# Causal self-attention, grouped cross-attention and gated experts over eight batches

A Trainium2 kernel in raw Bass, and a series of changes to it. Each change is traced through the code, then its result is given.

The kernel runs three parts: `cross_products` prepares the cross-attention matrices, `self_attention` computes layer norm and causal attention, and `cross_attention_and_experts` finishes each 128-token tile. In `self_attention` a batch has 44 units in 22 pairs; PE scores, masks, transposes and weighs units, while `BESIDE` places the steps of the projection products in 11 early and 11 late lists, one list per pair. Matrix operands are split into high and low parts by ACT, DVE and Pool, and `product` sums three matmuls in PSUM. SP moves the split queries and keys into two alternating `stack` buffers and moves `x_res` in and out of DRAM. Counting semaphores such as `gemm_full`, `gemm_drained`, `stacked`, `score_full`, `y_summed` and `y_ready` order the engines.

## The inputs

The reference program's inputs, by name, type and shape:

~~~text
x: float32 [8, 512, 512]
ctx_1024: float32 [8, 64, 256]
mask_BxS2_bf1: bool [8, 64]
L0_attn_Wq: float32 [16, 512, 32]
L0_attn_bq: float32 [16, 32]
L0_attn_Wk: float32 [16, 512, 32]
L0_attn_bk: float32 [16, 32]
L0_attn_Wv: float32 [16, 512, 32]
L0_attn_bv: float32 [16, 32]
L0_attn_Wo: float32 [512, 512]
L0_attn_bo: float32 [512]
L0_xattn_Wq: float32 [512, 2048]
L0_xattn_Wk: float32 [256, 1024]
L0_xattn_Wv: float32 [256, 1024]
L0_xattn_Wo: float32 [2048, 512]
L0_ffn_A: float32 [8, 64, 512]
L0_ffn_Bw: float32 [8, 512, 64]
L0_ffn_Wg: float32 [8, 512]
~~~

## The kernel

This version passes the check below. Parts that the changes do not touch are left out, as marked.

~~~python
import concourse.bass as bass
from concourse import mybir
from concourse.alu_op_type import AluOpType as ALU
from contextlib import ExitStack
F32 = mybir.dt.float32
F32R = mybir.dt.float32r
F16 = mybir.dt.float16
BF16 = mybir.dt.bfloat16
U8 = mybir.dt.uint8
ACT = mybir.ActivationFunctionType
AX = mybir.AxisListType.X
P = 128
B, T, D = 8, 512, 512
TT = T // P
KT = D // P
H, HD = 16, D // 16
QUADS = H * HD // P
HQ = H // QUADS
XH, XG, XD = 16, 8, 128
S = 64
DC = 256
CT = DC // P
E, R = 8, 64
SCALING = 4.0
EPS = 1e-5
MASKED = -1e30
def raw(ap):
    return ap.bitcast(F32)
def product(nc, out, lhs, rhs, start, stop):
    pairs = [(lhs[0], rhs[0]), (lhs[0], rhs[1]), (lhs[1], rhs[0])]
    for n, (a, b) in enumerate(pairs):
        last = nc.tensor.matmul(out, a, b, start=start and n == 0, stop=stop and n == 2)
    return last
def wait_all(engine, *waits):
    values = [v if isinstance(v, int) else engine.snap(v) for _, v in waits]
    for (sem, _), v in zip(waits, values):
        engine.wait_ge(sem, v)
def cross_products(nc, w_group, ctx_t, m_dram, vw_dram, w_self, self_split, x, xn, ident, vw_out, vw_stored):
    HH = XH // XG
    BP = B // 2
    KV = 2 * CT * XD
    COLS = KV + 2 * HH * D
    USES, BANKS = 2 + HH * KT + BP * HH, 6
    assert USES % BANKS == 0
    BS = B * S
    with ExitStack() as ctx:
        def sb(name, shape, dt):
            return ctx.enter_context(nc.sbuf_tensor("c_" + name, shape, dt))
        def sem(name):
            return ctx.enter_context(nc.semaphore("c_" + name))
# ... lines 51 to 61 left out
        bank = [ctx.enter_context(nc.psum_tensor(f"c_bank{n}", [P, 512], F32)) for n in range(BANKS)]
# ... lines 63 to 76 left out
        def wslice(w, par, kind):
            if kind in "kv":
                at = 0 if kind == "k" else KV // 2
                return w[:, par, at:at + KV // 2].rearrange("p (t d) -> p t d", t=CT)
            at = KV + (HH * D if kind == "o" else 0)
            return w[:, par, at:at + HH * D].rearrange("p (h c) -> p h c", h=HH)
# ... lines 83 to 87 left out
            def load_self(k):
                sp.dma_start(ws_raw[:, k % 2, :], w_self[:, k, :]).then_inc(ws_loaded[k % 2], 16)
# ... lines 90 to 124 left out
            def low(n, par):
                pool.wait_ge(w_hi_ready, n + 1)
                nc.gpsimd.tensor_tensor(w_lo[:, par, :], w_raw[:, par, :], raw(w_hi[:, par, :]),
                                        ALU.subtract).then_inc(w_lo_ready, 1)
# ... lines 129 to 136 left out
        def _(act):
            def split_hi(pair, par):
                act.wait_ge(w_loaded[par], pair * 16 + 16)
                nc.scalar.activation(w_hi[:, par, :], w_raw[:, par, :], ACT.Copy).then_inc(w_hi_ready, 1)
            def group(pair, par, more, self_tile=None):
                n = pair * 2 + par
                for kv in range(2):
                    act.wait_ge(bank_full, n * USES + kv + 1)
                    nc.scalar.activation(kv_hi[:, par, kv, :], bank[kv][:, :], ACT.Copy,
                                         scale=XD ** -0.5 if kv == 0 else 1.0).then_inc(kv_hi_ready, 1)
                if more:
                    split_hi(pair + par, 1 - par)
# ... lines 149 to 163 left out
            def split_self(k):
                act.wait_ge(ws_loaded[k % 2], k // 2 * 16 + 16)
                nc.scalar.activation(ws_hi[:, k, 0:D], ws_raw[:, k % 2, 0:D], ACT.Copy, scale=HD ** -0.5).then_inc(ws_hi_ready, 1)
                nc.scalar.activation(ws_hi[:, k, D:], ws_raw[:, k % 2, D:], ACT.Copy).then_inc(ws_hi_ready, 1)
# ... lines 168 to 182 left out
            def split_self(k):
                dve.wait_ge(ws_hi_ready, 2 * k + 2)
                nc.vector.scalar_tensor_tensor(ws_lo[:, k, 0:D], ws_raw[:, k % 2, 0:D], HD ** -0.5, raw(ws_hi[:, k, 0:D]),
                                               ALU.mult, ALU.subtract).then_inc(ws_lo_ready, 1)
                nc.vector.tensor_tensor(ws_lo[:, k, D:], ws_raw[:, k % 2, D:], raw(ws_hi[:, k, D:]), ALU.subtract).then_inc(ws_lo_ready, 1)
# ... lines 188 to 229 left out
        def _(pe):
            pe.wait_ge(ctx_lo_ready, 1)
            def group(n, par, first):
# ... lines 233 to 236 left out
                def drained(u):
                    before, m = (u - BANKS, n) if u >= BANKS else (u - BANKS + USES, n - 1)
                    if u < BANKS and first:
                        return
                    if before < 2:
                        pe.wait_ge(kv_lo_ready, m * 2 + before + 1)
                    elif before < 2 + HH * KT:
                        pe.wait_ge((m_by_act, m_by_dve)[before % 2], m * 4 + (before - 2) // 2 + 1)
                    else:
                        pe.wait_ge((vw_by_act, vw_by_dve)[before % 2], m * 4 + (before - 2 - HH * KT) // 2 + 1)
                for kv, kind in enumerate("kv"):
                    drained(kv)
                    for t in range(CT):
                        last = product(nc, bank[kv][:, :], [wslice(w, par, kind)[:, t, :] for w in (w_hi, w_lo)],
                                       [c[:, t, :] for c in (c_hi, c_lo)], t == 0, t == CT - 1)
                    last.then_inc(bank_full, 1)
                pe.wait_ge(kv_lo_ready, n * 2 + 1)
                if first:
# ... lines 255 to 266 left out
            group(0, 0, True)
            group(1, 1, False)
            with pe.Fori(1, XG // 2) as i:
                group(i * 2, 0, False)
                group(i * 2 + 1, 1, False)
def units_of_batch():
    out = []
    for q in range(QUADS):
        for i in range(TT):
            step = max(1, TT // (i + 1)) if i < 2 else 1
            step = min(step, HQ)
            for j in range(0, HQ, step):
                out.append((q, i, list(range(j, j + step))))
    return out
STEPS = {"xt": 1, "yt": 1, "qk": KT, "v": 2 * KT, "o": KT}
TURNED_FROM = [2, 3, 9, 4]
LENGTH = {"xt": 2, "yt": 2, "qk": 3, "v": 1.5, "o": 3}
def beside_pairs(uses, pairs, front, length):
    out, filled = [[] for _ in range(pairs)], []
    rest = length - sum(LENGTH[kind] * STEPS[kind] for _, kind, _ in uses[:front])
    done, pair = 0, 0
    for at, (b, kind, n) in enumerate(uses):
        for k in range(STEPS[kind]):
            if at < front:
                pair = at
            else:
                pair = max(pair, front + int(done / rest * (pairs - front)), filled[at - 2] + 1 if at > 1 else 0)
                pair = max(pair, TURNED_FROM[n]) if kind == "yt" else pair
                done += LENGTH[kind]
            out[pair].append(((b, kind, n), k))
        filled.append(pair)
    return out
def self_attention(nc, x, self_split, bias_self, bo, x1_dram, xn, ident, vw_stored, m_dram, m_raw):
    UNITS = units_of_batch()
    NU = len(UNITS)
    PQ = NU // QUADS
    NP = NU // 2
    GROUPS = QUADS * TT
    V3 = 3 * HD
    WQ, WK, WV, WO = (n * D for n in range(4))
    ENDS = [q * TT + i if heads[-1] == HQ - 1 else None for q, i, heads in UNITS]
    AHEAD = [(0, "xt", k) for k in range(KT)] + [(0, *u) for u in (("qk", 0), ("qk", 1), ("v", 0), ("v", 1), ("qk", 2))]
    def early(b):
        ends = [(b - 1, "yt", 3)] + [(b - 1, "o", t) for t in range(TT)]
        return [(b, *u) for u in (("qk", 3), ("v", 2), ("v", 3), ("qk", 4), ("qk", 5))] + (ends if b else [])
    def late(b):
        more = b + 1 < B
        uses = [(b, "qk", 6), (b, "qk", 7)] + [(b + 1, "xt", k) for k in range(KT)] * more
        uses += [(b + 1, "qk", 0), (b + 1, "qk", 1)] * more + [(b, "yt", 0), (b, "yt", 1)]
        return uses + [(b + 1, "v", 0), (b + 1, "v", 1), (b + 1, "qk", 2)] * more + [(b, "yt", 2)]
    LAST = [(B - 1, "yt", 3)] + [(B - 1, "o", t) for t in range(TT)]
    def length(uses):
        return sum(LENGTH[kind] * STEPS[kind] for _, kind, _ in uses)
    BESIDE = [steps for b in range(B) for steps in (*beside_pairs(early(b), NP // 2, 1, length(early(1))),
                                                    *beside_pairs(late(b), NP // 2, 2, length(late(0))))]
    USES = AHEAD + [use for b in range(B) for use in early(b) + late(b)] + LAST
    NUMBER = {use: u for u, use in enumerate(USES)}
    FILLED = [[use for use, k in steps if k == STEPS[use[1]] - 1] for steps in BESIDE]
    def pairs_filling(use):
        return [g for g, uses in enumerate(FILLED) if use in uses][0]
    for b in range(B):
        assert all(2 * (pairs_filling((b, "qk", n)) + 2) >= b * NU + (n // 2 - 1) * PQ for n in (5, 7))
        assert all(pairs_filling((b, "v", n)) >= b * NP + 1 for n in (2, 3))
    with ExitStack() as ctx:
        def sb(name, shape, dt):
            return ctx.enter_context(nc.sbuf_tensor("a_" + name, shape, dt))
        def pb(name):
            return ctx.enter_context(nc.psum_tensor("a_" + name, [P, 512], F32))
        def sem(name):
            return ctx.enter_context(nc.semaphore("a_" + name))
        w_hi, w_lo = self_split
        bias = sb("bias", [P, 3, QUADS], F32)
        bias_q = sb("bias_q", [P, QUADS], F32)
        bo_all = sb("bo_all", [P, D], F32)
        ident_bf = sb("ident_bf", [P, P], BF16)
        causal = sb("causal", [P, P], F32)
        causal_bf = sb("causal_bf", [P, P], BF16)
        minus_half = sb("minus_half", [P, TT], F32)
        x_res = sb("x_res", [P, TT, D], F32)
# ... lines 346 to 353 left out
        Q_LO, Q_HI, K_HI, K_LO = range(4)
# ... lines 355 to 384 left out
        TAIL_BANK = {LAST[0]: turned[0], LAST[3]: score[0], LAST[4]: score[1]}
        for t in range(2):
            TAIL_BANK[LAST[1 + t]] = gemm[(NUMBER[B - 1, "yt", 2] + 1 + t) % 2]
        def bank_of(use):
            return TAIL_BANK[use] if use in TAIL_BANK else gemm[NUMBER[use] % 2]
        def drained(use):
            return NUMBER[use] + 1
        def values(u, part):
            half, pair = divmod(u, 2)
            return v[:, pair * 2:pair * 2 + 2, half * H // 2:(half + 1) * H // 2, part, :]
        def rest(u):
            return v_rest[:, u % 2, :].rearrange("p (t h d) -> p t h d", t=2, d=HD)
        def pair_units(g):
            return (2 * g, 2 * g + 1) if 0 <= g < B * NP else ()
        STACK_DMAS = 16 * 3 * HQ
        @block.sync
        def _(sp):
            def load_x(b):
                sp.dma_start(xn[:, :, :], x[b].rearrange("(t p) c -> p t c", p=P)).then_inc(x_loaded, 16)
            def stack_quad(b, q):
                sp.wait_ge(gemm_drained, drained((b, "qk", 2 * q + 1)))
                st = stack[q % 2]
                for j in range(HQ):
                    rows = slice(j * HD, (j + 1) * HD)
                    for r, (of_q, of_k) in enumerate([(Q_HI, K_HI), (Q_HI, K_LO), (Q_LO, K_HI)]):
                        sp.dma_start(raw(st[r * HD:(r + 1) * HD, :, j, :]),
                                     raw(qk[q % 2][rows, of_q:of_k + 1:of_k - of_q, :])).then_inc(stacked[q % 2], 16)
            def store_x1(b):
                for t in range(TT):
                    sp.wait_ge(gemm_drained, drained((b, "o", t)))
                    sp.dma_start(x1_dram[b, t * P:(t + 1) * P, :], x_res[:, t, :]).then_inc(x1_stored, 16)
            sp.dma_start(bias[:, :, :], bias_self).then_inc(small_loaded, 16)
            sp.dma_start(bo_all[:, :], bo.to_broadcast([P, D])).then_inc(small_loaded, 16)
            sp.wait_ge(gemm_drained, drained((0, "xt", KT - 1)))
            load_x(1)
            stack_quad(0, 0)
            for b in range(B):
                stack_quad(b, 1)
                stack_quad(b, 2)
                if b:
                    store_x1(b - 1)
                stack_quad(b, 3)
                if b:
                    sp.wait_ge(x1_stored, b * TT * 16)
                sp.dma_start(x_res[:, :, :], x[b].rearrange("(t p) c -> p t c", p=P)).then_inc(x_res_loaded, 16)
                if b + 2 < B:
                    sp.wait_ge(gemm_drained, drained((b + 1, "xt", KT - 1)))
                    load_x(b + 2)
                if b + 1 < B:
                    stack_quad(b + 1, 0)
            sp.wait_ge(vw_stored, XG * 64 + 64)
            sp.dma_start(m_raw, m_dram[0].rearrange("p g m -> p (g m)")).then_inc(m_loaded, 16)
            store_x1(B - 1)
            sp.wait_ge(m_loaded, 16)
            sp.wait_ge(x1_stored, B * TT * 16)
        @block.gpsimd
        def _(pool):
            nc.gpsimd.memset(causal[:, :], 0.0).then_inc(consts_pool, 1)
            nc.gpsimd.memset(minus_half[:, :], -0.5).then_inc(consts_pool, 1)
            pool.wait_ge(consts_pool, 2)
            nc.gpsimd.affine_select(out=causal[:, :], in_=causal[:, :], compare_op=ALU.is_ge, fill=MASKED,
                                    base=0, pattern=[[-1, P]], channel_multiplier=1).then_inc(consts_pool, 1)
            pool.wait_ge(small_loaded, 32)
            def reciprocal_deviation(b):
                pool.wait_ge(var_ready, b)
                nc.gpsimd.tensor_tensor(rstd[:, :], var_eps[:, :], minus_half[:, :], ALU.pow).then_inc(rstd_ready, 1)
            def values_third(b, u):
                pool.wait_ge(v2_ready, b * 4 + u + 1)
                nc.gpsimd.tensor_tensor(values(u, 2), rest(u), values(u, 1), ALU.subtract).then_inc(v_ready, 1)
            values_third(0, 0)
            values_third(0, 1)
            for b in range(B):
                for g in range(GROUPS):
                    q, i = divmod(g, TT)
                    pool.wait_ge(y_summed, b * GROUPS + g + 1)
                    nc.gpsimd.tensor_tensor(y[:, i, q * P:(q + 1) * P].rearrange("p (h d) -> p h d", h=HQ),
                                            y_sum[:, g % 2, :].rearrange("p (h d) -> p h d", h=HQ),
                                            y_rec[:, g % 2, :].unsqueeze(2).to_broadcast([P, HQ, HD]),
                                            ALU.mult).then_inc(y_ready, 1)
                    if g == 1:
                        values_third(b, 2)
                        values_third(b, 3)
                    if g == 2 and b + 1 < B:
                        reciprocal_deviation(b + 1)
                    if g == 2 * TT + 2:
                        pool.wait_ge(x_res_loaded, b * 16 + 16)
                        nc.gpsimd.tensor_tensor(x_res[:, :, :], x_res[:, :, :], bo_all[:, :].unsqueeze(1).to_broadcast([P, TT, D]),
                                                ALU.add).then_inc(x_res_ready, 1)
                    if g in (3 * TT + 1, 3 * TT + 2) and b + 1 < B:
                        values_third(b + 1, g - 3 * TT - 1)
        @block.scalar
        def _(act):
            def high_part(use):
                b, kind, n = use
                bank = bank_of(use)
                act.wait_ge(gemm_full, NUMBER[use] + 1)
                if kind == "xt":
                    nc.scalar.activation(xt_hi[:, n, :], bank[:, :], ACT.Copy).then_inc(xt_hi_ready, 1)
                elif kind == "yt":
                    nc.scalar.activation(yt_hi[:, n, :], bank[:, :], ACT.Identity, bias=bias[:, 2, n:n + 1]).then_inc(yt_hi_ready, 1)
                elif kind == "qk":
                    q, part = divmod(n, 2)
                    if part == 0 and b * 2 + q // 2:
                        act.wait_ge(stacked[q % 2], (b * 2 + q // 2) * STACK_DMAS)
                    nc.scalar.activation(qk[q % 2][:, (Q_HI, K_HI)[part], :], bank[:, :], ACT.Identity,
                                         bias=bias_q[:, q:q + 1] if part == 0 else bias[:, 1, q:q + 1]).then_inc(qk_hi_ready, 1)
                elif kind == "v":
                    nc.scalar.activation(values(n, 0), bank[:, :].rearrange("p (t h d) -> p t h d", t=2, d=HD),
                                         ACT.Copy).then_inc(v1_ready, 1)
            def values_second(use):
                act.wait_ge(gemm_drained, drained(use))
                nc.scalar.activation(values(use[2], 1), rest(use[2]), ACT.Copy).then_inc(v2_ready, 1)
            def exps(s):
                q, i, heads = UNITS[s % NU]
                width = (i + 1) * P
                act.wait_ge(max_ready, s + 1)
                for k, j in enumerate(heads):
                    c = (q * TT + i) * HQ + j
                    ins = nc.scalar.activation(probs[:, s % 2, k * width:(k + 1) * width],
                                               score[s % 2][:, k * width:(k + 1) * width], ACT.Exp,
                                               bias=neg_max[:, c:c + 1], accum_out=sums[:, c:c + 1])
                ins.then_inc(probs_ready, 1)
            def probs_hi(s):
                q, i, heads = UNITS[s % NU]
                width = (i + 1) * P * len(heads)
                act.wait_ge(turned_full, s + 1)
                nc.scalar.activation(pt_hi[:, s % 4, 0:width], turned[s % 2][:, 0:width], ACT.Copy).then_inc(pt_hi_ready, 1)
            for use in AHEAD:
                if use[1:] == ("qk", 0):
# ... lines 514 to 531 left out
        def _(dve):
            nc.vector.tensor_copy(ident_bf[:, :], ident[:, :]).then_inc(consts_ready, 1)
            dve.wait_ge(consts_pool, 3)
            nc.vector.tensor_copy(causal_bf[:, :], causal[:, :]).then_inc(consts_ready, 1)
            def ln_stats(b, t):
                dve.wait_ge(x_loaded, b * 16)
                nc.vector.bn_stats(stats[:, t, :], xn[:, t, :]).then_inc(stats_ready, 1)
            def ln_moments(b, t):
                dve.wait_ge(stats_ready, (b - 1) * TT + t + 1)
                nc.vector.memset(beat[:, t:t + 1], 0.0).then_inc(moments_ready, 1)
                nc.vector.bn_aggr(moments[:, t, :], stats[:, t, :]).then_inc(moments_ready, 1)
            def ln_variance(b):
                dve.wait_ge(moments_ready, 2 * TT * b)
                nc.vector.tensor_scalar(var_eps[:, :], moments[:, :, 1], EPS, None, ALU.add).then_inc(var_ready, 1)
            def ln_normalise(b, t):
                dve.wait_ge(rstd_ready, b)
                nc.vector.tensor_scalar(xn[:, t, :], xn[:, t, :], moments[:, t, 0:1], rstd[:, t:t + 1],
                                        ALU.subtract, ALU.mult).then_inc(xn_ready, 1)
            def low_part(use):
# ... lines 551 to 555 left out
                elif kind == "yt":
                    dve.wait_ge(yt_hi_ready, b * QUADS + n + 1)
                    ins = nc.vector.scalar_tensor_tensor(yt_lo[:, n, :], bank[:, :], bias[:, 2, n:n + 1], raw(yt_hi[:, n, :]),
                                                         ALU.add, ALU.subtract)
                elif kind == "qk":
                    q, part = divmod(n, 2)
                    dve.wait_ge(qk_hi_ready, (b * QUADS + q) * 2 + part + 1)
                    ins = nc.vector.scalar_tensor_tensor(qk[q % 2][:, (Q_LO, K_LO)[part], :], bank[:, :],
                                                         bias_q[:, q:q + 1] if part == 0 else bias[:, 1, q:q + 1],
# ... lines 565 to 577 left out
            def row_max(s):
                q, i, heads = UNITS[s % NU]
                width, k = (i + 1) * P, len(heads)
                c = (q * TT + i) * HQ + heads[0]
                dve.wait_ge(score_full, s + 1)
                nc.vector.tensor_reduce(neg_max[:, c:c + k], score[s % 2][:, 0:k * width].rearrange("p (h s) -> p h s", h=k),
                                        AX, ALU.max, negate=True).then_inc(max_ready, 1)
            def probs_lo(s):
                q, i, heads = UNITS[s % NU]
                width = (i + 1) * P * len(heads)
                dve.wait_ge(pt_hi_ready, s + 1)
                nc.vector.tensor_tensor(pt_lo[:, s % 4, 0:width], turned[s % 2][:, 0:width], pt_hi[:, s % 4, 0:width],
                                        ALU.subtract).then_inc(pt_ready, 1)
# ... lines 591 to 634 left out
        def _(pe):
            def step_of_product(use, k):
                b, kind, n = use
                u, out = NUMBER[use], bank_of(use)
                if k == 0:
                    if kind == "xt" and b:
                        pe.wait_ge(xn_ready, b * TT)
                    if kind == "yt":
                        pe.wait_ge(y_ready, b * GROUPS + (n + 1) * TT)
                    if u > 1 and use not in TAIL_BANK:
                        pe.wait_ge(gemm_drained, drained(USES[u - 2]))
                if kind in ("xt", "yt"):
                    for t in range(TT):
                        last = nc.tensor.transpose(out[:, t * P:(t + 1) * P], (xn if kind == "xt" else y)[:, t, n * P:(n + 1) * P],
                                                   ident[:, :])
                elif kind == "qk":
                    if n == 0:
                        pe.wait_ge(gemm_drained, drained((b, "xt", k)))
                    col = (WQ, WK)[n % 2] + n // 2 * P
                    last = product(nc, out[:, :], [w[:, k, col:col + P] for w in (w_hi, w_lo)],
                                   [xt[:, k, :] for xt in (xt_hi, xt_lo)], k == 0, k == KT - 1)
                elif kind == "v":
                    half, pair = divmod(n, 2)
                    t, k4 = divmod(k, KT)
                    col, tok = WV + half * D // 2, (pair * 2 + t) * P
                    last = product(nc, out[:, t * D // 2:(t + 1) * D // 2], [xt[:, k4, tok:tok + P] for xt in (xt_hi, xt_lo)],
                                   [w[:, k4, col:col + D // 2] for w in (w_hi, w_lo)], k4 == 0, k4 == KT - 1)
                else:
                    if n == 0 or use in LAST:
                        pe.wait_ge(gemm_drained, drained((b, "yt", k)))
                    last = product(nc, out[:, :], [yt[:, k, n * P:(n + 1) * P] for yt in (yt_hi, yt_lo)],
                                   [w[:, k, WO:WO + D] for w in (w_hi, w_lo)], k == 0, k == KT - 1)
                if k == STEPS[kind] - 1:
                    last.then_inc(gemm_full, 1)
            def whole_product(use):
                for k in range(STEPS[use[1]]):
                    step_of_product(use, k)
            def scores(s):
                b, n = divmod(s, NU)
                q, i, heads = UNITS[n]
                if n % PQ == 0:
                    pe.wait_ge(stacked[q % 2], (b * 2 + q // 2 + 1) * STACK_DMAS)
                if s > 1:
                    pe.wait_ge(probs_ready, s - 1)
                width = (i + 1) * P
                st = stack[q % 2]
                for k, j in enumerate(heads):
                    at = k * width
                    nc.tensor.matmul(score[s % 2][:, at:at + width], st[:, 0, j, i * P:(i + 1) * P], st[:, 1, j, 0:width],
                                     start=k == 0, stop=False)
            def mask(s):
                q, i, heads = UNITS[s % NU]
                width = (i + 1) * P
                for k in range(len(heads)):
                    at = k * width
                    last = nc.tensor.matmul(score[s % 2][:, at + i * P:at + width], ident_bf[:, :], causal_bf[:, :],
                                            start=False, stop=k == len(heads) - 1)
                last.then_inc(score_full, 1)
            def turn(s):
                q, i, heads = UNITS[s % NU]
                pe.wait_ge(probs_ready, s + 1)
                if s > 1:
                    pe.wait_ge(pt_ready, s - 1)
                for c in range((i + 1) * len(heads)):
                    last = nc.tensor.transpose(turned[s % 2][:, c * P:(c + 1) * P], probs[:, s % 2, c * P:(c + 1) * P],
                                               ident[:, :])
                last.then_inc(turned_full, 1)
            def weigh(s):
                b, n = divmod(s, NU)
                q, i, heads = UNITS[n]
                g = q * TT + i
                pe.wait_ge(pt_ready, s + 1)
                if heads[0] == 0:
                    if b * GROUPS + g > 1:
                        pe.wait_ge(y_summed, b * GROUPS + g - 1)
# ... lines 710 to 720 left out
                if ENDS[n] is not None:
                    last.then_inc(y_full, 1)
            for use in AHEAD:
                whole_product(use)
# ... lines 725 to 740 left out
            for s in pair_units(B * NP - 1):
                weigh(s)
            pe.wait_ge(gemm_drained, drained((B - 1, "yt", 2)))
            for use in LAST[1:]:
                for k in range(KT - 1):
# ... lines 746 to 749 left out
def cross_attention_and_experts(nc, x1_dram, m_raw, m_dram, vw_dram, mask, w_experts, w_gate, out):
    HS = XH * S
    HALF = XG // 2
    PAIRS = HS // P
    MW = XG * KT * 2 * S
    assert MW == XG * D and MW == KT * 2 * D
    def neighbour(b, t, d):
        bb, tt = b + (t + d) // TT, (t + d) % TT
        if isinstance(b, int) and not 0 <= bb < B:
            return None
        return bb, tt, bb * TT + tt
    with ExitStack() as ctx:
        def sb(name, shape, dt):
            return ctx.enter_context(nc.sbuf_tensor("b_" + name, shape, dt))
        def pb(name, shape=(P, 512)):
            return ctx.enter_context(nc.psum_tensor("b_" + name, list(shape), F32))
        def sem(name):
            return ctx.enter_context(nc.semaphore("b_" + name))
# ... lines 768 to 813 left out
        CHUNKS = 4
        MC = MW // CHUNKS
        m_lo_by_pool, m_lo_by_dve = sem("m_lo_by_pool"), sem("m_lo_by_dve")
        vw_loaded, vw_hi_ready = sem("vw_loaded"), sem("vw_hi_ready")
        M_BESIDE = ((), (0,), (1, 2), (3,))
        VW_POOL, VW_DVE = (0, 2, 3), (1,)
# ... lines 820 to 835 left out
        GATE_STEPS = 6
# ... lines 837 to 849 left out
        def is_tile(b):
            return not (isinstance(b, int) and b >= B)
        def chunk(c):
            return slice(c * MC, (c + 1) * MC)
        def m_lo_count(b):
            return b * CHUNKS + 2
        @block.sync
        def _(sp):
            def load_x1(tile):
                b, t, _ = tile
                sp.dma_start(x1[:, t, :], x1_dram[bass.ds(b, 1), t * P:(t + 1) * P, :].rearrange("b p c -> p (b c)")).then_inc(x1_loaded[t], 16)
            def load_m(b):
                sp.dma_start(m_raw[:, :], m_dram[bass.ds(b, 1)].rearrange("b p g m -> p (b g m)")).then_inc(m_loaded, 16)
            def load_vw(b):
                sp.dma_start(vw_raw[:, :], vw_dram[bass.ds(b, 1)].rearrange("b p g m -> p (b g m)")).then_inc(vw_loaded, 16)
            def step(b, t, par):
# ... lines 866 to 871 left out
                if t == 1 and is_tile(b) and is_tile(b + 1):
# ... lines 873 to 875 left out
                    else:
                        wait_all(sp, (vw_lo_by_pool, (b + 1) * len(VW_POOL)), (vw_lo_by_dve, (b + 1) * len(VW_DVE)))
                    load_vw(b + 1)
                if ahead and done:
# ... lines 880 to 887 left out
            load_x1((0, 1, 1))
            sp.dma_start(mask_u8[:, :], mask.to_broadcast([P, B * S])).then_inc(small_loaded, 16)
            load_vw(0)
            load_x1((0, 2, 2))
            load_x1((0, 3, 3))
            sp.dma_start(wg_raw[:, :, :], w_gate).then_inc(wg_loaded, 16)
            sp.wait_ge(vw_lo_by_pool, len(VW_POOL))
            sp.wait_ge(vw_lo_by_dve, len(VW_DVE))
            sp.dma_start(vw_raw[:, :].rearrange("p (k w) -> p k w", k=KT), w_experts).then_inc(we_loaded, 16)
            run(sp, step)
# ... lines 898 to 900 left out
        def _(pool):
            def deviation(k, n):
                pool.wait_ge(var_ready[k], n + 1)
                nc.gpsimd.tensor_tensor(ln[k][3][:, :], ln[k][2][:, :], minus_half[:, :], ALU.pow).then_inc(rstd_ready[k], 1)
            def m_low(b, c, par):
                pool.wait_ge(m_hi_ready, b * CHUNKS + c + 1)
                nc.gpsimd.tensor_tensor(m_lo[par][:, chunk(c)], m_raw[:, chunk(c)], raw(m_hi[par][:, chunk(c)]), ALU.subtract)\
                    .then_inc(m_lo_by_pool, 1)
            def vw_low(b, c):
                pool.wait_ge(vw_hi_ready, b * CHUNKS + c + 1)
                nc.gpsimd.tensor_tensor(vw_lo[:, chunk(c)], vw_raw[:, chunk(c)], raw(vw_hi[:, chunk(c)]), ALU.subtract)\
                    .then_inc(vw_lo_by_pool, 1)
            def we_low(k):
                pool.wait_ge(we_hi_ready, k + 1)
                nc.gpsimd.tensor_tensor(we_lo[:, k, :], vw_raw[:, chunk(k)], raw(we_hi[:, k, :]), ALU.subtract).then_inc(we_lo_by_pool, 1)
            def step(b, t, par):
# ... lines 917 to 925 left out
                if is_tile(b):
                    n = b * TT + t
                    pool.wait_ge(scale_ready, n + 1)
                    nc.gpsimd.tensor_tensor(probs[:, :, :], probs[:, :, :], row_scale[:, :].unsqueeze(2).to_broadcast([P, XH, S]),
                                            ALU.mult).then_inc(probs_ready, 1)
                if done:
                    deviation(3, done[2])
# ... lines 933 to 955 left out
        def _(act):
            def copy_hi(dst, src, full, count, ready):
                act.wait_ge(full, count)
                nc.scalar.activation(dst, src, ACT.Copy).then_inc(ready, 1)
            def split_m(b, c, par):
                if c == 0 and not (isinstance(b, int) and b == 0):
                    act.wait_ge(m_loaded, b * 16)
                    if not (isinstance(b, int) and b == 1):
                        act.wait_ge(score_full, (b - 1) * TT)
                nc.scalar.activation(m_hi[par][:, chunk(c)], m_raw[:, chunk(c)], ACT.Copy).then_inc(m_hi_ready, 1)
            def split_vw(b, c):
                if c == 0:
                    act.wait_ge(vw_loaded, b * 16 + 16)
                if not (isinstance(b, int) and b == 0):
                    act.wait_ge(attended_full, (b * TT - 1) * CHUNKS + c + 1)
                nc.scalar.activation(vw_hi[:, chunk(c)], vw_raw[:, chunk(c)], ACT.Copy).then_inc(vw_hi_ready, 1)
            def flat(ap):
                return ap[:, :, :].rearrange("p k w -> p (k w)")
# ... lines 974 to 1024 left out
        def _(dve):
            def low(dst, psum, hi, hi_ready, count, ready):
                dve.wait_ge(hi_ready, count)
                nc.vector.tensor_tensor(dst, psum, raw(hi), ALU.subtract).then_inc(ready, 1)
            def flat(ap):
                return ap[:, :, :].rearrange("p k w -> p (k w)")
# ... lines 1031 to 1038 left out
            def normalise(k, src, n):
                _, moments, _, rstd, xn = ln[k]
                dve.wait_ge(rstd_ready[k], n + 1)
                nc.vector.tensor_scalar(xn[:, :], src, moments[:, 0:1], rstd[:, :], ALU.subtract, ALU.mult).then_inc(xn_ready[k], 1)
            def layernorm2_moments(tile):
                b, t, n = tile
                dve.wait_ge(x1_loaded[t], b * 16 + 16)
                layernorm_moments(2, x1[:, t, :], n)
            def choose_expert(n, t):
# ... lines 1048 to 1051 left out
                dve.wait_ge(gate_step, s + 1)
                nc.vector.tensor_reduce(gate_negmax[:, :], logits[:, :], AX, ALU.max, negate=True).then_inc(gate_max_ready, 1)
                dve.wait_ge(gate_exp_ready, n + 1)
                nc.vector.tensor_reduce(gate_top[:, :], gate_exp[:, :], AX, ALU.max).then_inc(gate_step, 1)
                nc.vector.reciprocal(gate_inv[:, :], gate_sum[:, :]).then_inc(gate_step, 1)
                dve.wait_ge(gate_step, s + 3)
# ... lines 1058 to 1060 left out
                dve.wait_ge(gate_step, s + 4)
                nc.vector.tensor_reduce(gate_best[:, :], gate_rank[:, :], AX, ALU.max).then_inc(gate_step, 1)
                dve.wait_ge(gate_step, s + 5)
                nc.vector.tensor_scalar(gate_one[:, :], gate_rank[:, :], gate_best[:, :], None, ALU.is_equal).then_inc(gate_step, 1)
                dve.wait_ge(gate_step, s + 6)
            def m_low(c):
                dve.wait_ge(m_hi_ready, c + 1)
                nc.vector.tensor_tensor(m_lo[0][:, chunk(c)], m_raw[:, chunk(c)], raw(m_hi[0][:, chunk(c)]), ALU.subtract)\
                    .then_inc(m_lo_by_dve, 1)
            def vw_low(b, c):
                dve.wait_ge(vw_hi_ready, b * CHUNKS + c + 1)
                nc.vector.tensor_tensor(vw_lo[:, chunk(c)], vw_raw[:, chunk(c)], raw(vw_hi[:, chunk(c)]), ALU.subtract)\
                    .then_inc(vw_lo_by_dve, 1)
            def we_low(k):
                dve.wait_ge(we_hi_ready, k + 1)
                nc.vector.tensor_tensor(we_lo[:, k, :], vw_raw[:, chunk(k)], raw(we_hi[:, k, :]), ALU.subtract).then_inc(we_lo_by_dve, 1)
            def step(b, t, par):
# ... lines 1078 to 1092 left out
                if here is not None:
                    dve.wait_ge(score_full, here + 1)
                    s = score[:, :, :].rearrange("p a (h s) -> p (a h) s", s=S)
                    nc.vector.tensor_tensor(probs[:, :, :], s, mask_add[:, bass.ds(b, 1), :].to_broadcast([P, XH, S]),
                                            ALU.add).then_inc(masked, 1)
                    dve.wait_ge(masked, here + 1)
                    nc.vector.tensor_reduce(row_max[:, :], probs[:, :, :], AX, ALU.max).then_inc(max_ready, 1)
                    dve.wait_ge(max_ready, here + 1)
                    nc.vector.tensor_tensor(probs[:, :, :], probs[:, :, :], row_max[:, :].unsqueeze(2).to_broadcast([P, XH, S]),
# ... lines 1102 to 1152 left out
            nc.vector.tensor_scalar(mask_add[:, :, :], mask_f[:, :].rearrange("p (b s) -> p b s", b=B), 1.0, -MASKED,
                                    ALU.subtract, ALU.mult).then_inc(consts_ready, 1)
            nc.vector.tensor_reduce(any_key[:, :], mask_f[:, :].rearrange("p (b s) -> p b s", b=B), AX, ALU.max).then_inc(consts_ready, 1)
            dve.wait_ge(consts_ready, 3)
            for c in VW_DVE:
# ... lines 1158 to 1160 left out
        def _(pe):
            def transpose_tile(bank, src, width, ready, count, full):
                pe.wait_ge(ready, count)
                for k in range(width):
                    last = nc.tensor.transpose(bank[:, k * P:(k + 1) * P], src(k), ident[:, :])
                last.then_inc(full, 1)
            def view_m(m, half, k):
                return m[:, :].rearrange("p (g k w) -> p g k w", g=XG, k=KT)[:, half * HALF:(half + 1) * HALF, k, :]
            def turn_ahead(tile):
                transpose_tile(turn[0], lambda k: ln[2][4][:, k * P:(k + 1) * P], KT, xn_ready[2], tile[2] + 1, xt2_full)
            def make_scores(b, t, n, par):
# ... lines 1172 to 1178 left out
                for half in range(2):
                    o = score[:, half, :]
                    for k in range(KT):
                        last = product(nc, o, [x[:, k, :] for x in (xt2_hi, xt2_lo)],
                                       [view_m(m[par], half, k) for m in (m_hi, m_lo)], k == 0, k == KT - 1)
                last.then_inc(score_full, 1)
            def step(b, t, par):
                done, gated, made_tile, ahead, before = (neighbour(b, t, d) for d in (-1, -2, -3, 1, -4))
# ... lines 1187 to 1202 left out
                if done:
# ... lines 1204 to 1207 left out
                    for g in range(PAIRS):
                        c, first = divmod(g, PAIRS // CHUNKS)
                        if dt_ == 0 and first == 0:
                            if c in VW_DVE:
                                pe.wait_ge(vw_lo_by_dve, db * len(VW_DVE) + VW_DVE.index(c) + 1)
                            else:
                                pe.wait_ge(vw_lo_by_pool, db * len(VW_POOL) + VW_POOL.index(c) + 1)
                        last = product(nc, summed[:, :], [p[:, g, :] for p in (pt_hi, pt_lo)],
                                       [w[:, g * D:(g + 1) * D] for w in (vw_hi, vw_lo)], g == 0, g == PAIRS - 1)
                        if first == PAIRS // CHUNKS - 1:
                            last.then_inc(attended_full, 1)
                if made_tile:
                    transpose_tile(turn[1], lambda k: hidden[:, k * P:(k + 1) * P], KT, hidden_ready, made_tile[2] + 1, ht_full)
# ... lines 1221 to 1224 left out
                if gated:
# ... lines 1226 to 1233 left out
                    for k in range(KT):
                        nc.tensor.matmul(gate[:, 0:2 * E], xt3_hi[:, k, :], wg[:, k, :, :].rearrange("p h e -> p (h e)"),
                                         start=k == 0, stop=False)
                        last = nc.tensor.matmul(gate[:, 0:E], xt3_lo[:, k, :], wg[:, k, 0, :], start=False, stop=k == KT - 1)
                    last.then_inc(gate_full, 1)
                    for k in range(KT):
                        last = product(nc, hid[:, :], [x[:, k, :] for x in (xt3_hi, xt3_lo)],
                                       [w[:, k, 0:D] for w in (we_hi, we_lo)], k == 0, k == KT - 1)
                    last.then_inc(hid_full, 1)
                if made_tile:
                    n = made_tile[2]
# ... lines 1245 to 1249 left out
                    for k in range(KT):
                        last = product(nc, summed[:, :], [h[:, k, :] for h in (ht_hi, ht_lo)],
                                       [w[:, k, D:2 * D] for w in (we_hi, we_lo)], k == 0, k == KT - 1)
                    last.then_inc(made_full, 1)
            pe.wait_ge(consts_pool, 3)
            turn_ahead((0, 0, 0))
            run(pe, step)
def build(nc, x, mask, w_group, ctx_t, w_self, bias_self, bo, w_experts, w_gate, out):
    m_dram = nc.dram_tensor("m_dram", [B, P, XG, KT * 2 * S], F32, kind="Internal").ap()
    vw_dram = nc.dram_tensor("vw_dram", [B, P, XG, D], F32, kind="Internal").ap()
    x1_dram = nc.dram_tensor("x1_dram", [B, T, D], F32, kind="Internal").ap()
    with ExitStack() as ctx:
        shared = ctx.enter_context(nc.sbuf_tensor("shared", [P, XG * D], F32))
        vw_stored = ctx.enter_context(nc.semaphore("vw_stored"))
        with ExitStack() as inner:
            self_split = [inner.enter_context(nc.sbuf_tensor(f"w_self_{n}", [P, KT, 4 * D], F32R)) for n in ("hi", "lo")]
            xn = inner.enter_context(nc.sbuf_tensor("xn", [P, TT, D], F32))
            ident = inner.enter_context(nc.sbuf_tensor("ident", [P, P], F32))
# ... lines 1268 to 1271 left out
def kernel(x, ctx_1024, mask_BxS2_bf1, L0_attn_Wq, L0_attn_bq, L0_attn_Wk, L0_attn_bk, L0_attn_Wv, L0_attn_bv, L0_attn_Wo,
# ... lines 1273 to 1276 left out
    def rows(a):
        return a.reshape(-1, P, a.shape[-1]).transpose(1, 0, 2)
# ... lines 1279 to 1294 left out
    aps = {k: nc.dram_tensor(k + "_dram", a.shape, mybir.dt.from_np(a.dtype), kind="ExternalInput").ap() for k, a in arrays.items()}
    out = nc.dram_tensor("out_dram", [B, T, D], F32, kind="ExternalOutput").ap()
# ... lines 1297 to 1300 left out
~~~

## The check

Each version is built for the chip and then run in the instruction-level simulator with its race detector on. The run must end, and the outputs must be finite and agree with the reference within bounds. A version can fail by a data race (a PSUM bank conflict among them), a semaphore race, a deadlock, NaN or inf, wrong values, a read of memory that it has not written, or a refusal by the build. The simulator fills memory that was never written with NaN and refuses most reads of bytes that still belong to an earlier tile.

## Change 1, to the kernel above

~~~diff
--- before.py
+++ after.py
@@ -279,7 +279,6 @@
                 out.append((q, i, list(range(j, j + step))))
     return out
 STEPS = {"xt": 1, "yt": 1, "qk": KT, "v": 2 * KT, "o": KT}
-TURNED_FROM = [2, 3, 9, 4]
 LENGTH = {"xt": 2, "yt": 2, "qk": 3, "v": 1.5, "o": 3}
 def beside_pairs(uses, pairs, front, length):
     out, filled = [[] for _ in range(pairs)], []
@@ -291,7 +290,6 @@
                 pair = at
             else:
                 pair = max(pair, front + int(done / rest * (pairs - front)), filled[at - 2] + 1 if at > 1 else 0)
-                pair = max(pair, TURNED_FROM[n]) if kind == "yt" else pair
                 done += LENGTH[kind]
             out[pair].append(((b, kind, n), k))
         filled.append(pair)
~~~

The change deletes TURNED_FROM and the floor it set on the pair in which a "yt" use is placed by beside_pairs. Two things are to be checked: whether in late(B - 1), which lacks the next batch's uses, each "yt" step's y_ready wait follows on PE the weigh calls it depends on, and whether ("yt", 3) in early(b) still follows the last weigh of batch b - 1.

In `late(B - 1)` `more` is False, which leaves ("qk", 6), ("qk", 7) and three "yt" uses. With front 2, `rest` is 98 - 24 = 74. The two products take lists 0 and 1, and ("yt", 0) and ("yt", 1) take list 2. For ("yt", 2), `int(4 / 74 * 9)` is 0 and `filled[2] + 1` is 3. List 3 of the late half is pair 14 of batch 7, units 28 and 29.

That step waits for `y_ready` at 7 * 16 + 12 = 124. The 124th increment is Pool's multiply for g = 11, which needs `y_summed` 124, and that group ends when weigh(32) raises `y_full`. Unit 32 is in pair 16. The closing `for s in pair_units(B * NP - 1):` weighs a pair after its own list, so even weigh(28), the end of g = 10, lies ahead. PE waits for Pool, Pool for sums, and the sums for weigh calls behind PE's wait.

("yt", 3) in `early(b)` has `done` 48 and lands in list 1 + int(48 / 98 * 10) = 5, past batch b - 1's last weigh. That place holds.

Verdict: it deadlocks.

Result: the version deadlocked.

~~~text
DeadlockException: Deadlock detected!
simulate(): machine quiescent with 29 timeline(s) still parked — deadlock:
  core 0 I-1498: parked on SemWait { wait: SyncWait { sync_type: semaphore, id: 139, ant_name: Some("a_gemm_drained"), wait_mode: sem_ge_imm, wait_value: Some(189), wait_reg: None }, receive_overhead_ns: 0 }
  core 0 I-15041: parked on SemWait { wait: SyncWait { sync_type: semaphore, id: 155, ant_name: Some("a_y_ready"), wait_mode: sem_ge_imm, wait_value: Some(124), wait_reg: None }, receive_overhead_ns: 12 }
  core 0 I-15397: parked on DeviceAcquire { device: Engine { engine: Pool, component: WAIT_STAGE }, role: OTHER, parts: DeviceParts { mask: 65535, mode: 0 } }
[cut]
~~~

## Change 2, to the kernel above

This one passes the check and is taken as given; a later change starts from it.

~~~diff
--- before.py
+++ after.py
@@ -307,25 +307,25 @@
     ENDS = [q * TT + i if heads[-1] == HQ - 1 else None for q, i, heads in UNITS]
     AHEAD = [(0, "xt", k) for k in range(KT)] + [(0, *u) for u in (("qk", 0), ("qk", 1), ("v", 0), ("v", 1), ("qk", 2))]
     def early(b):
-        ends = [(b - 1, "yt", 3)] + [(b - 1, "o", t) for t in range(TT)]
-        return [(b, *u) for u in (("qk", 3), ("v", 2), ("v", 3), ("qk", 4), ("qk", 5))] + (ends if b else [])
+        uses = [(b, *u) for u in (("qk", 3), ("v", 2), ("v", 3), ("qk", 4), ("qk", 5))] + [(b - 1, "yt", 3)] * (b > 0)
+        return uses + [(b, "qk", 6), (b, "qk", 7)] + [(b - 1, "o", 0)] * (b > 0)
     def late(b):
-        more = b + 1 < B
-        uses = [(b, "qk", 6), (b, "qk", 7)] + [(b + 1, "xt", k) for k in range(KT)] * more
-        uses += [(b + 1, "qk", 0), (b + 1, "qk", 1)] * more + [(b, "yt", 0), (b, "yt", 1)]
-        return uses + [(b + 1, "v", 0), (b + 1, "v", 1), (b + 1, "qk", 2)] * more + [(b, "yt", 2)]
+        uses = [(b + 1, "xt", 0)] * (b + 1 < B)
+        for t in range(1, TT):
+            uses += [(b - 1, "o", t)] * (b > 0) + [(b + 1, "xt", t)] * (b + 1 < B)
+        uses += [(b + 1, "qk", 0), (b + 1, "qk", 1)] * (b + 1 < B) + [(b, "yt", 0), (b, "yt", 1)]
+        return uses + [(b + 1, "v", 0), (b + 1, "v", 1), (b + 1, "qk", 2)] * (b + 1 < B) + [(b, "yt", 2)]
     LAST = [(B - 1, "yt", 3)] + [(B - 1, "o", t) for t in range(TT)]
     def length(uses):
         return sum(LENGTH[kind] * STEPS[kind] for _, kind, _ in uses)
     BESIDE = [steps for b in range(B) for steps in (*beside_pairs(early(b), NP // 2, 1, length(early(1))),
-                                                    *beside_pairs(late(b), NP // 2, 2, length(late(0))))]
+                                                    *beside_pairs(late(b), NP // 2, 0, length(late(1))))]
     USES = AHEAD + [use for b in range(B) for use in early(b) + late(b)] + LAST
     NUMBER = {use: u for u, use in enumerate(USES)}
     FILLED = [[use for use, k in steps if k == STEPS[use[1]] - 1] for steps in BESIDE]
     def pairs_filling(use):
         return [g for g, uses in enumerate(FILLED) if use in uses][0]
     for b in range(B):
-        assert all(2 * (pairs_filling((b, "qk", n)) + 2) >= b * NU + (n // 2 - 1) * PQ for n in (5, 7))
         assert all(pairs_filling((b, "v", n)) >= b * NP + 1 for n in (2, 3))
     with ExitStack() as ctx:
         def sb(name, shape, dt):
@@ -403,14 +403,16 @@
                 sp.dma_start(xn[:, :, :], x[b].rearrange("(t p) c -> p t c", p=P)).then_inc(x_loaded, 16)
             def stack_quad(b, q):
                 sp.wait_ge(gemm_drained, drained((b, "qk", 2 * q + 1)))
+                if b * QUADS + q > 1:
+                    sp.wait_ge(score_full, b * NU + (q - 1) * PQ)
                 st = stack[q % 2]
                 for j in range(HQ):
                     rows = slice(j * HD, (j + 1) * HD)
                     for r, (of_q, of_k) in enumerate([(Q_HI, K_HI), (Q_HI, K_LO), (Q_LO, K_HI)]):
                         sp.dma_start(raw(st[r * HD:(r + 1) * HD, :, j, :]),
                                      raw(qk[q % 2][rows, of_q:of_k + 1:of_k - of_q, :])).then_inc(stacked[q % 2], 16)
-            def store_x1(b):
-                for t in range(TT):
+            def store_x1(b, tiles):
+                for t in tiles:
                     sp.wait_ge(gemm_drained, drained((b, "o", t)))
                     sp.dma_start(x1_dram[b, t * P:(t + 1) * P, :], x_res[:, t, :]).then_inc(x1_stored, 16)
             sp.dma_start(bias[:, :, :], bias_self).then_inc(small_loaded, 16)
@@ -421,10 +423,9 @@
             for b in range(B):
                 stack_quad(b, 1)
                 stack_quad(b, 2)
-                if b:
-                    store_x1(b - 1)
                 stack_quad(b, 3)
                 if b:
+                    store_x1(b - 1, range(TT))
                     sp.wait_ge(x1_stored, b * TT * 16)
                 sp.dma_start(x_res[:, :, :], x[b].rearrange("(t p) c -> p t c", p=P)).then_inc(x_res_loaded, 16)
                 if b + 2 < B:
@@ -434,7 +435,7 @@
                     stack_quad(b + 1, 0)
             sp.wait_ge(vw_stored, XG * 64 + 64)
             sp.dma_start(m_raw, m_dram[0].rearrange("p g m -> p (g m)")).then_inc(m_loaded, 16)
-            store_x1(B - 1)
+            store_x1(B - 1, range(TT))
             sp.wait_ge(m_loaded, 16)
             sp.wait_ge(x1_stored, B * TT * 16)
         @block.gpsimd
@@ -466,7 +467,7 @@
                         values_third(b, 3)
                     if g == 2 and b + 1 < B:
                         reciprocal_deviation(b + 1)
-                    if g == 2 * TT + 2:
+                    if g == 3 * TT:
                         pool.wait_ge(x_res_loaded, b * 16 + 16)
                         nc.gpsimd.tensor_tensor(x_res[:, :, :], x_res[:, :, :], bo_all[:, :].unsqueeze(1).to_broadcast([P, TT, D]),
                                                 ALU.add).then_inc(x_res_ready, 1)
@@ -669,6 +670,15 @@
             def whole_product(use):
                 for k in range(STEPS[use[1]]):
                     step_of_product(use, k)
+            def mask(s):
+                q, i, heads = UNITS[s % NU]
+                width = (i + 1) * P
+                if s > 1:
+                    pe.wait_ge(probs_ready, s - 1)
+                for k in range(len(heads)):
+                    at = k * width
+                    nc.tensor.matmul(score[s % 2][:, at + i * P:at + width], ident_bf[:, :], causal_bf[:, :],
+                                     start=k == 0, stop=False)
             def scores(s):
                 b, n = divmod(s, NU)
                 q, i, heads = UNITS[n]
~~~

## Change 3, on top of change 2

This one passes the check and is taken as given; a later change starts from it.

~~~diff
--- before.py
+++ after.py
@@ -670,15 +670,6 @@
             def whole_product(use):
                 for k in range(STEPS[use[1]]):
                     step_of_product(use, k)
-            def mask(s):
-                q, i, heads = UNITS[s % NU]
-                width = (i + 1) * P
-                if s > 1:
-                    pe.wait_ge(probs_ready, s - 1)
-                for k in range(len(heads)):
-                    at = k * width
-                    nc.tensor.matmul(score[s % 2][:, at + i * P:at + width], ident_bf[:, :], causal_bf[:, :],
-                                     start=k == 0, stop=False)
             def scores(s):
                 b, n = divmod(s, NU)
                 q, i, heads = UNITS[n]
~~~

## Change 4, on top of change 3

~~~diff
--- before.py
+++ after.py
@@ -307,14 +307,13 @@
     ENDS = [q * TT + i if heads[-1] == HQ - 1 else None for q, i, heads in UNITS]
     AHEAD = [(0, "xt", k) for k in range(KT)] + [(0, *u) for u in (("qk", 0), ("qk", 1), ("v", 0), ("v", 1), ("qk", 2))]
     def early(b):
-        uses = [(b, *u) for u in (("qk", 3), ("v", 2), ("v", 3), ("qk", 4), ("qk", 5))] + [(b - 1, "yt", 3)] * (b > 0)
-        return uses + [(b, "qk", 6), (b, "qk", 7)] + [(b - 1, "o", 0)] * (b > 0)
+        ends = [(b - 1, "yt", 3)] + [(b - 1, "o", t) for t in range(TT)]
+        return [(b, *u) for u in (("qk", 3), ("v", 2), ("v", 3), ("qk", 4), ("qk", 5))] + (ends if b else [])
     def late(b):
-        uses = [(b + 1, "xt", 0)] * (b + 1 < B)
-        for t in range(1, TT):
-            uses += [(b - 1, "o", t)] * (b > 0) + [(b + 1, "xt", t)] * (b + 1 < B)
-        uses += [(b + 1, "qk", 0), (b + 1, "qk", 1)] * (b + 1 < B) + [(b, "yt", 0), (b, "yt", 1)]
-        return uses + [(b + 1, "v", 0), (b + 1, "v", 1), (b + 1, "qk", 2)] * (b + 1 < B) + [(b, "yt", 2)]
+        more = b + 1 < B
+        uses = [(b, "qk", 6), (b, "qk", 7)] + [(b + 1, "xt", k) for k in range(KT)] * more
+        uses += [(b + 1, "qk", 0), (b + 1, "qk", 1)] * more + [(b, "yt", 0), (b, "yt", 1)]
+        return uses + [(b + 1, "v", 0), (b + 1, "v", 1), (b + 1, "qk", 2)] * more + [(b, "yt", 2)]
     LAST = [(B - 1, "yt", 3)] + [(B - 1, "o", t) for t in range(TT)]
     def length(uses):
         return sum(LENGTH[kind] * STEPS[kind] for _, kind, _ in uses)
~~~

The change restores the kernel's former early(b) and late(b) and keeps front 0 for late, stack_quad's score_full wait and the later store_x1. Two things are to be checked: whether ("qk", 7), now spread by beside_pairs, is filled and stacked before scores needs quad 3, and whether store_x1 behind stack_quad(b, 3) lets x_res_loaded arrive without a circular wait with gpsimd at g == 3 * TT.

`late(b)` again begins with ("qk", 6) and ("qk", 7); with front 0, `rest` is 98 over 11 lists. The steps of ("qk", 7) have `done` 12, 15, 18 and 21, so they go to lists 1, 1, 2 and 2 and fill in pair 13. stack_quad(b, 3) waits for that drain and for `score_full` 44b + 22, which unit 21 in pair 10 supplies. `scores` asks for quad 3 at unit 33, in pair 16, so the product and its 12 DMAs have their place before that wait, and quad 1's reads are over.

The four "o" uses of batch b - 1 are in `early(b)`, the last filled in list 10, ahead of ("qk", 7). Once SP passes stack_quad(b, 3), `store_x1` needs no further PE step, and the `x1_stored` wait for b * 64 covers all stores before `x_res` is reloaded. Pool waits for that load at g == 12, after its multiply for g = 12. ("yt", 0) to ("yt", 2) need only 4, 8 and 12 multiplies of this batch. The later multiplies serve DVE's sums from g = 15 on and, with `x_res_ready`, batch b's ("yt", 3) and "o" uses in `early(b + 1)` or `LAST`, all behind what SP's load waits for, so no circle forms.

Verdict: it passes the check.

Result: the version passed the check.

## Change 5, to the kernel above

~~~diff
--- before.py
+++ after.py
@@ -279,11 +279,10 @@
                 out.append((q, i, list(range(j, j + step))))
     return out
 STEPS = {"xt": 1, "yt": 1, "qk": KT, "v": 2 * KT, "o": KT}
-TURNED_FROM = [2, 3, 9, 4]
 LENGTH = {"xt": 2, "yt": 2, "qk": 3, "v": 1.5, "o": 3}
-def beside_pairs(uses, pairs, front, length):
+def beside_pairs(uses, pairs, front):
     out, filled = [[] for _ in range(pairs)], []
-    rest = length - sum(LENGTH[kind] * STEPS[kind] for _, kind, _ in uses[:front])
+    rest = sum(LENGTH[kind] * STEPS[kind] for _, kind, _ in uses[front:])
     done, pair = 0, 0
     for at, (b, kind, n) in enumerate(uses):
         for k in range(STEPS[kind]):
@@ -291,7 +290,6 @@
                 pair = at
             else:
                 pair = max(pair, front + int(done / rest * (pairs - front)), filled[at - 2] + 1 if at > 1 else 0)
-                pair = max(pair, TURNED_FROM[n]) if kind == "yt" else pair
                 done += LENGTH[kind]
             out[pair].append(((b, kind, n), k))
         filled.append(pair)
@@ -315,10 +313,7 @@
         uses += [(b + 1, "qk", 0), (b + 1, "qk", 1)] * more + [(b, "yt", 0), (b, "yt", 1)]
         return uses + [(b + 1, "v", 0), (b + 1, "v", 1), (b + 1, "qk", 2)] * more + [(b, "yt", 2)]
     LAST = [(B - 1, "yt", 3)] + [(B - 1, "o", t) for t in range(TT)]
-    def length(uses):
-        return sum(LENGTH[kind] * STEPS[kind] for _, kind, _ in uses)
-    BESIDE = [steps for b in range(B) for steps in (*beside_pairs(early(b), NP // 2, 1, length(early(1))),
-                                                    *beside_pairs(late(b), NP // 2, 2, length(late(0))))]
+    BESIDE = [steps for b in range(B) for steps in (*beside_pairs(early(b), NP // 2, 1), *beside_pairs(late(b), NP // 2, 2))]
     USES = AHEAD + [use for b in range(B) for use in early(b) + late(b)] + LAST
     NUMBER = {use: u for u, use in enumerate(USES)}
     FILLED = [[use for use, k in steps if k == STEPS[use[1]] - 1] for steps in BESIDE]
~~~

The change removes TURNED_FROM and the length argument, so beside_pairs spreads each batch's own uses over all its pairs. Two things are to be checked: whether ("qk", 5) in early(0) is filled and stacked before PE reaches the scores that wait on stacked[0] for quad 2, and whether ("yt", 2) in late(B - 1) is placed after the weigh calls behind its y_ready wait.

`early(0)` has no `ends`, so after ("qk", 3) `rest` is 4 * 12 = 48 over ten lists. The steps of ("qk", 5) have `done` 36, 39, 42 and 45 and go to lists 8, 9, 9 and 10; only the last raises `gemm_full`. Quad 2 starts at unit 22, in pair 11. `stack_quad` has no wait on readers of `stack[q % 2]`; the assert stands for it by counting `2 * (pairs_filling((b, "qk", n)) + 2)` units as scored when a list fills a product. So scores(22) precedes the last step of list 10 on PE.

scores(22) waits for `stacked[0]` at 2 * 192 = 384, and stack_quad(0, 0) gave 192. The rest needs stack_quad(0, 2), which waits for `gemm_drained` 14: ("qk", 5) is use 13, after nine AHEAD uses and four early ones. PE waits for SP, SP for DVE's drain, and the drain for a step behind PE's wait.

In `late(B - 1)` `rest` is 6, and ("yt", 2) goes to list 2 + int(4 / 6 * 9) = 8, pair 19, past unit 32 in pair 16. That place holds but is never reached.

Verdict: it deadlocks.

Result: the version deadlocked.

~~~text
DeadlockException: Deadlock detected!
simulate(): machine quiescent with 40 timeline(s) still parked — deadlock:
  core 0 I-1023: parked on SemWait { wait: SyncWait { sync_type: semaphore, id: 139, ant_name: Some("a_gemm_drained"), wait_mode: sem_ge_imm, wait_value: Some(14), wait_reg: None }, receive_overhead_ns: 0 }
  core 0 I-1541: parked on SemWait { wait: SyncWait { sync_type: semaphore, id: 154, ant_name: Some("a_y_summed"), wait_mode: sem_ge_imm, wait_value: Some(8), wait_reg: None }, receive_overhead_ns: 35 }
  core 0 I-1543: parked on DeviceAcquire { device: Engine { engine: Pool, component: WAIT_STAGE }, role: OTHER, parts: DeviceParts { mask: 65535, mode: 0 } }
  core 0 I-1545: parked on DeviceAcquire { device: Engine { engine: Pool, component: WAIT_STAGE }, role: OTHER, parts: DeviceParts { mask: 65535, mode: 0 } }
[cut]
~~~

## Change 6, to the kernel above

~~~diff
--- before.py
+++ after.py
@@ -279,11 +279,10 @@
                 out.append((q, i, list(range(j, j + step))))
     return out
 STEPS = {"xt": 1, "yt": 1, "qk": KT, "v": 2 * KT, "o": KT}
-TURNED_FROM = [2, 3, 9, 4]
 LENGTH = {"xt": 2, "yt": 2, "qk": 3, "v": 1.5, "o": 3}
-def beside_pairs(uses, pairs, front, length):
+def beside_pairs(uses, pairs, front):
     out, filled = [[] for _ in range(pairs)], []
-    rest = length - sum(LENGTH[kind] * STEPS[kind] for _, kind, _ in uses[:front])
+    rest = sum(LENGTH[kind] * STEPS[kind] for _, kind, _ in uses[front:])
     done, pair = 0, 0
     for at, (b, kind, n) in enumerate(uses):
         for k in range(STEPS[kind]):
@@ -291,7 +290,6 @@
                 pair = at
             else:
                 pair = max(pair, front + int(done / rest * (pairs - front)), filled[at - 2] + 1 if at > 1 else 0)
-                pair = max(pair, TURNED_FROM[n]) if kind == "yt" else pair
                 done += LENGTH[kind]
             out[pair].append(((b, kind, n), k))
         filled.append(pair)
@@ -315,10 +313,7 @@
         uses += [(b + 1, "qk", 0), (b + 1, "qk", 1)] * more + [(b, "yt", 0), (b, "yt", 1)]
         return uses + [(b + 1, "v", 0), (b + 1, "v", 1), (b + 1, "qk", 2)] * more + [(b, "yt", 2)]
     LAST = [(B - 1, "yt", 3)] + [(B - 1, "o", t) for t in range(TT)]
-    def length(uses):
-        return sum(LENGTH[kind] * STEPS[kind] for _, kind, _ in uses)
-    BESIDE = [steps for b in range(B) for steps in (*beside_pairs(early(b), NP // 2, 1, length(early(1))),
-                                                    *beside_pairs(late(b), NP // 2, 2, length(late(0))))]
+    BESIDE = [steps for b in range(B) for steps in (*beside_pairs(early(b), NP // 2, 1), *beside_pairs(late(b), NP // 2, 2))]
     USES = AHEAD + [use for b in range(B) for use in early(b) + late(b)] + LAST
     NUMBER = {use: u for u, use in enumerate(USES)}
     FILLED = [[use for use, k in steps if k == STEPS[use[1]] - 1] for steps in BESIDE]
@@ -669,25 +664,25 @@
             def whole_product(use):
                 for k in range(STEPS[use[1]]):
                     step_of_product(use, k)
+            def mask(s):
+                q, i, heads = UNITS[s % NU]
+                width = (i + 1) * P
+                if s > 1:
+                    pe.wait_ge(probs_ready, s - 1)
+                for k in range(len(heads)):
+                    at = k * width
+                    nc.tensor.matmul(score[s % 2][:, at + i * P:at + width], ident_bf[:, :], causal_bf[:, :],
+                                     start=k == 0, stop=False)
             def scores(s):
                 b, n = divmod(s, NU)
                 q, i, heads = UNITS[n]
                 if n % PQ == 0:
                     pe.wait_ge(stacked[q % 2], (b * 2 + q // 2 + 1) * STACK_DMAS)
-                if s > 1:
-                    pe.wait_ge(probs_ready, s - 1)
                 width = (i + 1) * P
                 st = stack[q % 2]
                 for k, j in enumerate(heads):
                     at = k * width
-                    nc.tensor.matmul(score[s % 2][:, at:at + width], st[:, 0, j, i * P:(i + 1) * P], st[:, 1, j, 0:width],
-                                     start=k == 0, stop=False)
-            def mask(s):
-                q, i, heads = UNITS[s % NU]
-                width = (i + 1) * P
-                for k in range(len(heads)):
-                    at = k * width
-                    last = nc.tensor.matmul(score[s % 2][:, at + i * P:at + width], ident_bf[:, :], causal_bf[:, :],
+                    last = nc.tensor.matmul(score[s % 2][:, at:at + width], st[:, 0, j, i * P:(i + 1) * P], st[:, 1, j, 0:width],
                                             start=False, stop=k == len(heads) - 1)
                 last.then_inc(score_full, 1)
             def turn(s):
~~~

The change makes beside_pairs pace each list by its own length without TURNED_FROM, and rewrites mask to open the score accumulation and scores to close it. Two things are to be checked: whether the call sites outside the diff run mask(s) before scores(s), and whether ("qk", 5) in early(0) is filled and stacked before PE reaches the scores of quad 2.

Before the diff `scores` opened the bank with `start=k == 0`, and `mask` added with `start=False` and raised `score_full`, so the call sites run scores(s) first. The diff moves the opening into `mask` and touches no call site. scores(0) covers four heads of width 128 and now issues four matmuls on columns 0 to 511 of `score[0]`, all with `start=False`; mask(0), with unit 0's only `start=True`, comes behind them. `gemm`, `score` and `turned` take six banks and `bank` of `cross_products` six, while PSUM has eight, so at least four of the first six banks held `bank` before. The Trainium skill's PSUM page says a matmul without `first_mm` accumulates where an earlier matmul left the bit set. On such a bank scores(0) therefore reads an earlier tensor's bytes through `score[0]`; a chip would form wrong sums.

`early(0)` holds a second fault. `rest` is 48, so ("qk", 5) fills in list 10, while the assert counts pair 11 as scored by then. scores(22) would wait for `stacked[0]` 384, which stack_quad(0, 2) supplies only after that fill. Unit 22 lies far behind unit 0, so the unopened bank is met first.

Verdict: it reads memory that it has not written, or goes out of bounds.

Result: the version read memory that it had not written, or went out of bounds.

~~~text
RuntimeError: Attempt to read data for psum tensor a_score0 (id: 9) accessed memory that's potentially conflicting with
  - c_bank2 (line 62, 
~~~
